# A change to a kernel

A Trainium2 kernel in raw Bass. Each change is traced through the code before it is run; then its result is given, and at the end why.

## The inputs

From the reference program:

~~~python
kernel_name = 'mk_seq_postln_d4_jaxref_r8_2ce64b'
~~~

The reference program's inputs, by name, type and shape:

~~~text
L0_attn_query: float32 [1, 2048, 128]
L0_attn_Wq: float32 [128, 128]
L0_attn_bq: float32 [128]
L0_attn_Wk: float32 [128, 128]
L0_attn_bk: float32 [128]
L0_attn_Wv: float32 [128, 128]
L0_attn_bv: float32 [128]
L0_attn_Wo: float32 [128, 128]
L0_attn_bo: float32 [128]
L0_ffn_router_w: float32 [8, 128]
L0_ffn_router_b: float32 [8]
L0_ffn_w1: float32 [8, 1024, 128]
L0_ffn_b1: float32 [8, 1024]
L0_ffn_w2: float32 [8, 128, 512]
L0_ffn_b2: float32 [8, 128]
L1_attn_Wq: float32 [128, 128]
L1_attn_bq: float32 [128]
L1_attn_Wk: float32 [128, 128]
L1_attn_bk: float32 [128]
L1_attn_Wv: float32 [128, 128]
L1_attn_bv: float32 [128]
L1_attn_Wo: float32 [128, 128]
L1_attn_bo: float32 [128]
L1_attn_decay_param: float32 []
L1_ffn_w1_w: float32 [512, 128]
L1_ffn_w1_s: float32 [512]
L1_ffn_w2_w: float32 [512, 128]
L1_ffn_w2_s: float32 [512]
L1_ffn_h1_w: float32 [512, 512]
L1_ffn_h1_s: float32 [512]
L1_ffn_h2_w: float32 [512, 512]
L1_ffn_h2_s: float32 [512]
L1_ffn_w3_w: float32 [128, 512]
L1_ffn_w3_s: float32 [128]
L2_attn_W_in: float32 [128, 256]
L2_attn_conv_x_w: float32 [4, 1, 128]
L2_attn_conv_x_b: float32 [128]
L2_attn_conv_z_w: float32 [4, 1, 128]
L2_attn_conv_z_b: float32 [128]
L2_attn_W_xdbl: float32 [128, 96]
L2_attn_W_dt: float32 [64, 128]
L2_attn_inv_dt: float32 [128]
L2_attn_D: float32 [128]
L2_attn_W_out: float32 [256, 128]
L2_attn_b_out: float32 [128]
L2_ffn_wqkv: float32 [2, 128, 1536]
L2_ffn_q_scale: float32 [2, 64]
L2_ffn_k_scale: float32 [2, 64]
L2_ffn_wo: float32 [2, 512, 128]
L2_ffn_ln_g: float32 [2, 128]
L2_ffn_ln_b: float32 [2, 128]
L2_ffn_w1: float32 [2, 128, 682]
L2_ffn_b1: float32 [2, 682]
L2_ffn_w2: float32 [2, 341, 128]
L2_ffn_b2: float32 [2, 128]
L3_attn_scaling: float32 [64]
L3_attn_qkv_w: float32 [1536, 128]
L3_attn_qkv_b: float32 [1536]
L3_attn_o_w: float32 [128, 1024]
L3_attn_o_b: float32 [128]
L3_ffn_w1_w: float32 [512, 128]
L3_ffn_w1_s: float32 [512]
L3_ffn_w2_w: float32 [512, 128]
L3_ffn_w2_s: float32 [512]
L3_ffn_h1_w: float32 [512, 512]
L3_ffn_h1_s: float32 [512]
L3_ffn_h2_w: float32 [512, 512]
L3_ffn_h2_s: float32 [512]
L3_ffn_w3_w: float32 [128, 512]
L3_ffn_w3_s: float32 [128]
~~~

## The kernel

This version passes the check below. Parts that the changes do not touch are left out, as marked.

~~~python
from contextlib import ExitStack
import numpy as np
import concourse.bass as bass
from concourse import mybir
F32 = mybir.dt.float32
BF16 = mybir.dt.bfloat16
F16 = mybir.dt.float16
I32 = mybir.dt.int32
U32 = mybir.dt.uint32
ALU = mybir.AluOpType
ACT = mybir.ActivationFunctionType
AX = mybir.AxisListType
T, P, NT, NB = 2048, 128, 16, 4
HID2 = 341
BLK3 = [(0, 128), (128, 128), (256, 85)]
SPEC = [
    ("ident", 128), ("bmask", 128), ("hmask", 16), ("sin", 16), ("cos", 16), ("ones", 128),
    ("b0", 384), ("bo0", 128), ("rb", 8), ("iota8", 8), ("mb1", 64), ("mb2", 128),
    ("l1bq", 1), ("l1bk", 1), ("l1bkv", 256), ("l1bo", 128), ("decay", 1), ("expn", 128), ("tri", 128),
    ("trow", 128), ("scol", 1),
    ("f1s1", 4), ("f1s2", 4), ("f1h1", 4), ("f1h2", 4), ("f1s3", 128),
    ("cxw", 4), ("czw", 4), ("cxb", 1), ("czb", 1), ("invdt", 1), ("Dp", 1), ("bout", 128), ("acol", 16),
    ("qks", 256), ("lg", 2), ("lb", 2), ("fb1", 12), ("fb2", 256),
    ("scal", 1), ("qb", 16), ("kb", 4), ("vb", 256), ("ob", 128),
    ("f3s1", 4), ("f3s2", 4), ("f3h1", 4), ("f3h2", 4), ("f3s3", 128),
]
OFF, NC = {}, 0
# ... lines 28 to 30 left out
BSPEC = [("identb", 128), ("maskS", 192), ("selB", 2048), ("selC", 2048)]
BOFF, NBC = {}, 0
# ... lines 33 to 35 left out
class Eng:
    def __init__(self, sem):
        self.sem, self.n, self.ops, self.seen = sem, 0, [], {}
    def wait(self, *after):
        for t in after:
            if t is None:
                continue
            if isinstance(t, list):
                self.wait(*t)
                continue
            sem, v = t
            if self.seen.get(id(sem), 0) < v:
                self.seen[id(sem)] = v
                self.ops.append(lambda e, s=sem, n=v: e.wait_ge(s, n))
    def run(self, fn, *after):
        self.wait(*after)
        self.ops.append(fn)
    def do(self, fn, *after):
        self.wait(*after)
        self.n += 1
        self.ops.append(lambda e: fn(e).then_inc(self.sem, 1))
        return (self.sem, self.n)
    @property
    def last(self):
        return (self.sem, self.n)
class Ring:
    def __init__(self, bufs):
        self.bufs, self.free, self.i = bufs, [[] for _ in bufs], 0
    def take(self):
        k = self.i % len(self.bufs)
        self.i += 1
        return k, self.bufs[k], self.free[k]
    def release(self, k, *tokens):
        self.free[k] = list(tokens)
def program(nc, A, out, upto=8):
    ctx = ExitStack()
    with ctx:
        def sb(name, shape, dt=F32):
            return ctx.enter_context(nc.sbuf_tensor(name, shape, dt))
        X = sb("X", [P, NT, P])
        XT = sb("XT", [P, T + 1])
        CB = sb("CB", [P, NC])
        CBB = sb("CBB", [P, NBC], BF16)
# ... lines 79 to 81 left out
        NWK = 20860
        WK = sb("WK", [P, NWK])
        WO2 = sb("WO2", [P, 256])
        XB = sb("XB", [P, 4, P])
        Y = sb("Y", [P, 2, 4, P])
        ST = sb("ST", [P, 2, 4, 6])
        MV = sb("MV", [P, 2, 4, 2])
        NR = sb("NR", [P, 3, 256])
        PS = ctx.enter_context(nc.psum_tensor("PS", [P, 8, 512], F32))
        eye = CB[:, OFF["ident"][0]:OFF["ident"][0] + 128]
        def c(name, a=0, b=None, p0=0, p1=P):
            o, w = OFF[name]
            return CB[p0:p1, o + a:o + (w if b is None else b)]
        def cb(name, a=0, b=None, p0=0, p1=P):
            o, w = BOFF[name]
            return CBB[p0:p1, o + a:o + (w if b is None else b)]
        def wk(off, n):
            assert off + n <= NWK, (off, n)
            return WK[:, off:off + n]
        def sem(name):
            return ctx.enter_context(nc.semaphore(name))
        pe, act, dve, pool, sp = (Eng(sem(f"s_{n}")) for n in ("pe", "act", "dve", "pool", "sp"))
        engines = [pe, act, dve, pool, sp]
        def mm(o, l, r, start, stop, *after, sig=False, skip=False):
            f = lambda e: e.matmul(o, l, r, start=start, stop=stop, skip_group_check=skip)
            return pe.do(f, *after) if sig else pe.run(f, *after)
        def tr(o, i, *after, sig=False):
            f = lambda e: e.transpose(o, i, eye)
            return pe.do(f, *after) if sig else pe.run(f, *after)
        def av(o, i, func, *after, bias=0.0, scale=1.0):
            return act.do(lambda e: e.activation(o, i, func, bias=bias, scale=scale), *after)
        def tt(eng, o, a, b, op, *after):
            return eng.do(lambda e: e.tensor_tensor(o, a, b, op), *after)
        def ts(eng, o, a, s1, s2, op0, op1, *after):
            if op1 is None:
                return eng.do(lambda e: e.tensor_scalar(o, a, s1, None, op0), *after)
            return eng.do(lambda e: e.tensor_scalar(o, a, s1, s2, op0, op1), *after)
        def stt(o, a, s, b, op0, op1, *after):
            return dve.do(lambda e: e.scalar_tensor_tensor(out=o, in0=a, scalar=s, in1=b, op0=op0, op1=op1), *after)
        def cp(eng, o, i, *after):
            return eng.do(lambda e: e.tensor_copy(o, i), *after)
        def red(o, i, op, *after, negate=None):
            return dve.do(lambda e: e.tensor_reduce(o, i, AX.X, op, negate=negate), *after)
        def ms(eng, o, v, *after):
            return eng.do(lambda e: e.memset(o, v), *after)
        def rcp(o, i, *after):
            return dve.do(lambda e: e.reciprocal(o, i), *after)
        def load(dst, src, *after):
            s = sem(f"s_ld{load.n}")
            load.n += 1
            sp.run(lambda e: e.dma_start(dst, src).then_inc(s, 16), *after)
            return (s, 16)
        load.n = 0
        def barrier():
            ends = [e.last for e in (pe, act, dve, pool) if e.n]
            for e in (pe, act, dve, pool):
                e.wait(ends)
            return ends
        def rsqrt(o, v, n, slot, *after):
            a, b = NR[:, 0, slot:slot + n], NR[:, 1, slot:slot + n]
            t = dve.do(lambda e: e.tensor_single_scalar(a.bitcast(I32), v.bitcast(I32), 1, ALU.logical_shift_right), *after)
            t = ts(dve, o.bitcast(I32), a.bitcast(I32), -1.0, 1597463007.0, ALU.mult, ALU.add, t)
            for _ in range(3):
                t = tt(dve, a, o, o, ALU.mult, t)
                t = stt(b, a, -0.5, v, ALU.mult, ALU.mult, t)
                t = stt(o, b, 1.5, o, ALU.add, ALU.mult, t)
            return t
        def bank(b, n=512, p0=0, p1=P):
            return PS[p0:p1, b, 0:n]
        x_keep = nc.dram_tensor("x_keep", (P, T), F32, kind="Internal").ap()
        c1 = OFF["rb"][0]
# ... lines 153 to 166 left out
        def transpose_x(banks, shifted=False):
            ring = Ring(banks)
            done = []
            for b in range(NB):
# ... lines 171 to 173 left out
                if not shifted:
                    if b % 2:
                        u = av(XT[:, b * 512:(b + 1) * 512], bank(bk), ACT.Copy, t)
                    else:
                        u = cp(dve, XT[:, b * 512:(b + 1) * 512], bank(bk), t)
                    done.append(u)
                    ring.release(k, u)
                else:
                    u = cp(dve, XT[0:64, b * 512:(b + 1) * 512], bank(bk, p1=64), t)
                    v = av(XT[64:128, b * 512 + 1:(b + 1) * 512 + 1], bank(bk, p0=64), ACT.Copy, t)
                    done.append([u, v])
                    ring.release(k, u, v)
            return done
        def ln_stats(slot, y, tok):
            for j in range(4):
                s = dve.do(lambda e, j=j: e.bn_stats(ST[:, slot, j, :], y[:, j, :]), tok)
            for j in range(4):
                a = dve.do(lambda e, j=j: e.bn_aggr(MV[:, slot, j, :], ST[:, slot, j, :]), s)
            return a
        def ln_scale(slot, n, tok):
            var = NR[:, 2, slot * 4:slot * 4 + 4 * n]
            rs = NR[:, 2, 16 + slot * 4:16 + slot * 4 + 4 * n]
            s = ts(dve, var.rearrange("p (s j) -> p s j", j=4), MV[:, slot:slot + n, :, 1], 1e-5, None, ALU.add, None, tok)
            return rs, rsqrt(rs, var, 4 * n, slot * 4, s)
        def ln_pre(b, src, src_tok, slot, bias=None):
            y = Y[:, slot, :, :]
            xs = X[:, 4 * b:4 * b + 4, :]
            t0 = tt(dve, y, src, xs, ALU.add, src_tok, state["x"], state.get(("y", slot)))
            t = t0
            if bias is not None:
                t = tt(dve, y, y, bias.unsqueeze(1).broadcast_to([P, 4, P]), ALU.add, t)
            return t0, ln_stats(slot, y, t)
        def ln_post(b0, n, slot, tok):
            rs, s = ln_scale(slot, n, tok)
            for i in range(n):
                for j in range(4):
                    u = ts(dve, X[:, 4 * (b0 + i) + j, :], Y[:, slot + i, j, :], MV[:, slot + i, j, 0:1], rs[:, 4 * i + j:4 * i + j + 1], ALU.subtract, ALU.mult, s)
                state[("y", slot + i)] = u
            return u
        def ln_block(b, src, src_tok, slot, bias=None, pair=True):
            t0, a = ln_pre(b, src, src_tok, slot, bias)
            if not pair:
                return t0, ln_post(b, 1, slot, a)
            return t0, ln_post(b - 1, 2, slot - 1, a) if slot else None
        def l0_attn():
            wqkv, wo = W2[:, 0:384], W2[:, 384:512]
            Q, K, V = wk(0, 2048).rearrange("p (t f) -> p t f", t=NT), wk(2048, 2048).rearrange("p (t f) -> p t f", t=NT), wk(4096, NT * 129).rearrange("p (t f) -> p t f", t=NT)
            o = 4096 + NT * 129
            TMP = [wk(o + i * 512, 512) for i in range(2)]
# ... lines 223 to 225 left out
            R = wk(o, 576).rearrange("p (s f) -> p s f", s=4)
            o += 576
            QT, CQT = wk(o, 2048), wk(o + 2048, 2048)
            o += 4096
            NUM = [wk(o + i * 288, 288) for i in range(2)]
            o += 576
            AO = wk(o, 2048).rearrange("p (t f) -> p t f", t=NT)
            o += 2048
            SM = [wk(o + i * 64, 64) for i in range(2)]
            o += 128
            AT = QT
            xt = transpose_x([0, 1])
            one = ms(pool, V[:, :, 128], 1.0)
            ring = Ring([2, 3])
            tmp, k4r = Ring(TMP), Ring(K4)
# ... lines 241 to 243 left out
            def first(t):
# ... lines 245 to 253 left out
                a = red(sm[:, 0:32], g, ALU.max, a)
                a = tt(dve, g, g, sm[:, 0:32].unsqueeze(2).broadcast_to([P, 32, 8]), ALU.subtract, a)
                mid[t] = (kt, g, av(qk, qk, ACT.Exp, a), v)
            def second(t):
# ... lines 258 to 265 left out
                qd.append(q_)
                kk, kb, kfree = k4r.take()
                sn, cs = c("sin", t, t + 1), c("cos", t, t + 1)
                ts(dve, kb[:, 0, :], K[:, t, :], sn, None, ALU.mult, None, k_, kfree)
                ts(dve, kb[:, 1, :], K[:, t, :], cs, None, ALU.mult, None, k_)
                a = ts(dve, K[:, t, :], K[:, t, :], -1.0, 1.0, ALU.mult, ALU.add, dve.last)
                ts(dve, kb[:, 2, :], K[:, t, :], sn, None, ALU.mult, None, a)
                a = ts(dve, kb[:, 3, :], K[:, t, :], cs, None, ALU.mult, None, a)
                for s in range(4):
                    m = mm(bank(4 + s, 129), kb[:, s, :], V[:, t, 0:129], t == 0, t == NT - 1, a, v, one, sig=(s == 3))
                k4r.release(kk, m)
                return m
# ... lines 278 to 301 left out
            for t in range(NT):
# ... lines 303 to 309 left out
                N = [nb[:, 0:144], nb[:, 144:288]]
                pieces = [ts(dve, N[i], PS[:, bk, 0:144], c("sin", t, t + 1), None, ALU.mult, None, m, nfree) for i, (k, bk, m) in enumerate(toks)]
                for i, (k, bk, m) in enumerate(toks):
                    pieces[i] = stt(N[i], PS[:, bk, 144:288], c("cos", t, t + 1), N[i], ALU.mult, ALU.add, pieces[i])
                    ring.release(k, pieces[i])
                n2 = nb.rearrange("p (b f) -> p b f", b=2)
# ... lines 316 to 323 left out
            ring = Ring([0, 1])
            last_q = pe.last
            ev = []
            for b in range(NB):
# ... lines 328 to 344 left out
        def l0_ffn():
            G = wk(0, 128).rearrange("p (t e) -> p t e", t=NT)
            GT = wk(128, 2048)
            ACC = wk(2176, 2048).rearrange("p (t f) -> p t f", t=NT)
            H = [wk(4224 + i * 2048, 2048).rearrange("p (k n) -> p k n", k=4) for i in range(2)]
            S1 = [wk(8320 + i * 512, 512) for i in range(3)]
            L = wk(9856, 128).rearrange("p (t e) -> p t e", t=NT)
            M8 = wk(9984, 128).rearrange("p (t e) -> p t e", t=NT)
            IX = wk(10112, 128).rearrange("p (t e) -> p t e", t=NT)
            IF = wk(10240, 128).rearrange("p (t e) -> p t e", t=NT)
            GW = wk(10368, 64).rearrange("p (s t) -> p s t", s=4)
# ... lines 356 to 364 left out
            for t in range(NT):
                b2 = dve.do(lambda e, t=t: e.max_index(IX[:, t, :].bitcast(U32), M8[:, t, :], L[:, t, :]), b)
            a = cp(dve, IF[:, :, :], IX[:, :, :].bitcast(U32), b2)
            g = tt(dve, GW[:, 0, :], M8[:, :, 1], M8[:, :, 0], ALU.subtract, b)
            g = av(GW[:, 1, :], GW[:, 0, :], ACT.Exp, g)
            g = ts(dve, GW[:, 2, :], GW[:, 1, :], 1.0, None, ALU.add, None, g)
# ... lines 371 to 378 left out
            for b_ in range(NB):
                k, bk, free = ring.take()
                for j in range(4):
                    m = tr(PS[0:8, bk, j * 128:(j + 1) * 128], G[:, 4 * b_ + j, :], g, a, free, sig=(j == 3))
                u = av(GT[0:8, b_ * 512:(b_ + 1) * 512], bank(bk, p1=8), ACT.Copy, m)
                ring.release(k, u)
                gt.append(u)
            accd = [None] * NT
            for b_ in range(NB):
                k, bk, free = ring.take()
                for j in range(4):
                    t = 4 * b_ + j
                    m = mm(PS[:, bk, j * 128:(j + 1) * 128], GT[0:8, t * 128:(t + 1) * 128], c("mb2", p1=8), True, True, gt[b_], free, sig=(j == 3))
                u = cp(dve, ACC[:, 4 * b_:4 * b_ + 4, :], PS[:, bk, :].rearrange("p (t f) -> p t f", t=4), m)
                ring.release(k, u)
                accd[b_] = u
# ... lines 395 to 401 left out
            pend = []
            def second(e, b_, kh, hb, hd):
                k, bk, free = oring.take()
                w2e = W0[:, 8192 + e * 512:8192 + (e + 1) * 512].rearrange("p (k f) -> p k f", k=4)
                for j in range(4):
                    for kb in range(4):
                        m = mm(PS[:, bk, j * 128:(j + 1) * 128], hb[:, kb, j * 128:(j + 1) * 128], w2e[:, kb, :], kb == 0, kb == 3,
                               hd, d_moe[e], free, sig=(kb == 3 and j == 3))
                hr.release(kh, m)
                for j in range(4):
                    t = 4 * b_ + j
                    u = stt(ACC[:, t, :], PS[:, bk, j * 128:(j + 1) * 128], G[:, t, e:e + 1], ACC[:, t, :], ALU.mult, ALU.add, m, accd[b_])
                accd[b_] = u
                oring.release(k, u)
            for e in range(8):
                for b_ in range(NB):
                    kh, hb, hfree = hr.take()
                    hd = []
                    for kb in range(4):
                        k1, b1, f1 = ring.take()
                        m1 = mm(bank(b1), W0[:, e * 1024 + kb * 128:e * 1024 + (kb + 1) * 128], XT[:, b_ * 512:(b_ + 1) * 512], True, True,
                                d_moe[e], xt, f1, sig=True)
                        k2, b2, f2 = ring.take()
                        m2 = mm(bank(b2), W0[:, e * 1024 + 512 + kb * 128:e * 1024 + 512 + (kb + 1) * 128], XT[:, b_ * 512:(b_ + 1) * 512], True, True,
                                f2, sig=True)
                        ks, s1, sf = s1r.take()
                        a = av(s1, bank(b1), ACT.Silu, m1, sf, bias=c("mb1", e * 8 + kb, e * 8 + kb + 1))
                        ring.release(k1, a)
                        h = stt(hb[:, kb, :], bank(b2), c("mb1", e * 8 + 4 + kb, e * 8 + 5 + kb), s1, ALU.add, ALU.mult, m2, a, hfree)
                        ring.release(k2, h)
                        s1r.release(ks, h)
                        hd.append(h)
                        if kb == 1 and pend:
                            second(*pend.pop())
                    pend.append((e, b_, kh, hb, hd))
            second(*pend.pop())
            for b_ in range(NB):
                t0, u = ln_block(b_, ACC[:, 4 * b_:4 * b_ + 4, :], accd[b_], b_ % 2)
            state["x"] = u
        def l1_attn():
            w = W2[:, 520:1032]
            QT, KT = wk(0, 2048), wk(2048, 2048)
            K, V = wk(4096, 2048).rearrange("p (t f) -> p t f", t=NT), wk(6144, 2048).rearrange("p (t f) -> p t f", t=NT)
            DT, QD = wk(8192, 128), wk(8320, 2048)
            DROW, SC = wk(10368, 128), wk(10496, 16)
            M = wk(10512, 128)
            PT = [wk(10640 + i * 128, 128) for i in range(2)]
            OT = wk(10896, 2048)
            TM = [wk(12944 + i * 512, 512) for i in range(4)]
# ... lines 451 to 468 left out
            tr_ = Ring(TM)
            qd, kd, kvd = [], [], []
            for b in range(NB):
                s_ = slice(b * 512, (b + 1) * 512)
# ... lines 473 to 482 left out
                a = ts(dve, tb, bank(bk), c("l1bk"), 0.0, ALU.add, ALU.min, m, tf)
                a2 = ts(dve, KT[:, s_], bank(bk), c("l1bk"), 0.0, ALU.add, ALU.max, m)
                ring.release(k, a2)
                a = av(tb, tb, ACT.Exp, a)
                a = tt(dve, KT[:, s_], KT[:, s_], tb, ALU.add, a, a2)
                tr_.release(kt, a)
                kd.append(a)
            for t in range(NT):
                k, bk, free = ring.take()
# ... lines 492 to 497 left out
                x1 = av(tb[:, 128:256], tb[:, 128:256], ACT.Exp, x1)
                x1 = stt(tb[:, 0:128], tb[:, 0:128], 0.0, tb[:, 128:256], ALU.max, ALU.add, x1)
                x1 = ts(dve, K[:, t, :], tb[:, 0:128], SC[:, 6:7], None, ALU.mult, None, x1, d3)
                tr_.release(kt, x1)
# ... lines 502 to 504 left out
            ptr = Ring(PT)
            md = ms(dve, M, 0.0)
            od = []
            for t in range(NT):
                s_ = slice(t * 128, (t + 1) * 128)
                k, bk, free = ring.take()
                m = mm(bank(bk, 128), KT[:, s_], QT[:, s_], True, True, qd, kd, kvd, free, sig=True)
                kp, pb_, pf = ptr.take()
                a = tt(dve, pb_, bank(bk, 128), DT, ALU.mult, m, d1, pf)
# ... lines 514 to 522 left out
                m2 = mm(bank(bk, 128), K[:, t, :], V[:, t, :], True, True, free, sig=True)
                md = stt(M, M, SC[:, 7:8], bank(bk, 128), ALU.mult, ALU.add, m2, m, d4, md)
                ring3.release(k, md)
            ring = Ring([6, 7])
# ... lines 527 to 534 left out
        def tern(W, loaded, f):
# ... lines 536 to 545 left out
            for b in range(NB):
                s_ = slice(b * 512, (b + 1) * 512)
                for ob in range(4):
# ... lines 549 to 555 left out
                    ring.release(k1, a)
                    h = stt(H1[:, ob, s_], bank(b2), c(f + "s2", ob, ob + 1), s1, ALU.mult, ALU.mult, m2, a)
                    ring.release(k2, h)
                    s1r.release(ks, h)
                    hd[b].append(h)
            src, dst = H1, H2
            for wl, sc in ((h1, f + "h1"), (h2, f + "h2")):
                nd = [[] for _ in range(NB)]
                for b in range(NB):
                    s_ = slice(b * 512, (b + 1) * 512)
                    for ob in range(4):
                        k, bk, free = ring.take()
                        for kb in range(4):
                            m = mm(bank(bk), wl[:, kb, ob * 128:(ob + 1) * 128], src[:, kb, s_], kb == 0, kb == 3, hd[b], free, sig=(kb == 3))
                        a = av(dst[:, ob, s_], bank(bk), ACT.Gelu, m, hd[b], scale=c(sc, ob, ob + 1))
                        ring.release(k, a)
# ... lines 572 to 574 left out
            for b in range(NB):
                k, bk, free = ring.take()
                for j in range(4):
                    t = 4 * b + j
                    for kb in range(4):
                        m = mm(PS[:, bk, j * 128:(j + 1) * 128], src[:, kb, t * 128:(t + 1) * 128], w3[:, kb, :], kb == 0, kb == 3, hd[b], free, sig=(kb == 3 and j == 3))
                p3 = PS[:, bk, :].rearrange("p (t f) -> p t f", t=4)
                a = tt(dve, XB[:, :, :], p3, c(f + "s3").unsqueeze(1).broadcast_to([P, 4, P]), ALU.mult, m, state.get("xb"))
# ... lines 583 to 586 left out
        def mamba():
            w_in, w_x, w_dt = W2[:, 1032:1288], W2[:, 1288:1384], W2[0:64, 1384:1512]
            PX, PZ = wk(0, 2051), wk(2051, 2051)
            o = 4102
            U, ZS = wk(o, 2048), wk(o + 2048, 2048)
            DE, DU = wk(0, 2048), wk(2048, 2048)
            LOW = wk(o + 4096, 2048)
            YA = LOW
            SPL = wk(o + 6144, 1024).bitcast(BF16)
            o += 7168
            RB = [wk(o + i * 2048, 2048) for i in range(4)]
            xt = transpose_x([0, 1])
            z = [ms(dve, PX[:, 0:1], 0.0), ms(dve, PX[:, 2049:2051], 0.0), ms(dve, PZ[:, 0:1], 0.0), ms(dve, PZ[:, 2049:2051], 0.0)]
            zs = ms(pool, SPL[96:128, :], 0.0)
            ring = Ring([2, 3, 4, 5])
            cd = []
# ... lines 603 to 609 left out
            for src, wn, bn, dst, tmp in ((PX, "cxw", "cxb", U, RB[0]), (PZ, "czw", "czb", ZS, RB[1])):
                a = ts(dve, tmp, src[:, 0:T], c(wn, 0, 1), None, ALU.mult, None, cd, z)
                for j in range(1, 4):
                    a = stt(tmp, src[:, j:j + T], c(wn, j, j + 1), tmp, ALU.mult, ALU.add, a)
                if src is PX:
                    ud = av(dst, tmp, ACT.Silu, a, bias=c(bn))
                else:
                    zd = av(dst, tmp, ACT.Silu, a, bias=c(bn))
            conv_end = a
            BC = []
            ring = Ring([2, 3, 4, 5])
            for b in range(NB):
# ... lines 622 to 628 left out
                p32 = RB[2][0:32, s_]
                a = cp(dve, SPL[0:32, s_], PS[0:32, bk, :], m)
                r = tt(dve, p32, PS[0:32, bk, :], SPL[0:32, s_], ALU.subtract, a)
                ring.release(k, r)
                a = cp(dve, SPL[32:64, s_], p32, r)
                pm = RB[3][0:32, s_]
                a = cp(dve, pm, SPL[32:64, s_], a)
                a = tt(dve, p32, p32, pm, ALU.subtract, a)
                a = cp(dve, SPL[64:96, s_], p32, a)
                BC.append([a, l])
            dd = []
# ... lines 640 to 642 left out
            for b in range(NB):
                s_ = slice(b * 512, (b + 1) * 512)
                k, bk, free = ring.take()
                m = mm(bank(bk), w_dt, LOW[0:64, s_], True, True, BC[b], free, sig=True)
                a = av(E1[:, s_], bank(bk), ACT.Abs, m, iv, bias=inv2)
                r = ts(dve, DE[:, s_], bank(bk), inv2, 0.0, ALU.add, ALU.max, a, conv_end)
                ring.release(k, a, r)
# ... lines 650 to 654 left out
            dl = tt(dve, DU, DE, U, ALU.mult, a)
            ya = ts(pool, YA, U, c("Dp"), None, ALU.mult, None, BC, dd, ud, zs)
            ra, rh = Ring(RB[0:2]), Ring(RB[2:4])
            for r_ in (ra, rh):
# ... lines 659 to 664 left out
            for n in range(16):
                ka, da, fa = ra.take()
                e_ = av(da, DE, ACT.Exp, dl, fa, scale=-float(n + 1))
                kh, hb, fh = rh.take()
                for b in range(NB):
                    s_ = slice(b * 512, (b + 1) * 512)
                    k, bk, free = rB.take()
                    m = mm(bank(bk), cb("selB", n * 128, (n + 1) * 128), SPL[:, s_], True, True, BC, zs, d_cbb, free, sig=True)
                    w_ = tt(dve, hb[:, s_], DU[:, s_], bank(bk), ALU.mult, m, fh)
                    rB.release(k, w_)
                s = dve.do(lambda e, hb=hb, da=da: e.tensor_tensor_scan(hb, da, hb, 0.0, ALU.mult, ALU.add), e_, w_)
                ra.release(ka, s)
                for b in range(NB):
                    s_ = slice(b * 512, (b + 1) * 512)
                    k, bk, free = rC.take()
                    m = mm(bank(bk), cb("selC", n * 128, (n + 1) * 128), SPL[:, s_], True, True, free, sig=True)
                    w_ = tt(dve, hb[:, s_], hb[:, s_], bank(bk), ALU.mult, m, s)
                    rC.release(k, w_)
                ya = tt(pool, YA, YA, hb, ALU.add, w_, ya)
                rh.release(kh, ya)
            ring = Ring([0, 1])
            wo = A_wout
# ... lines 687 to 698 left out
        def local_layer(l):
# ... lines 700 to 705 left out
            def take(n):
                o[0] += n
                return wk(o[0] - n, n)
            CT = take(2048).rearrange("p (t s d) -> p t s d", t=NT, s=2)
            SN = take(2048).rearrange("p (t s d) -> p t s d", t=NT, s=2)
            QK = [take(1024) for _ in range(2)]
            RO = [take(1024) for _ in range(2)]
            PB = take(1024)
            VV = [take(520).rearrange("p (h d) -> p h d", h=8) for _ in range(5)]
            QT = [take(512).rearrange("p (h n) -> p h n", h=4) for _ in range(2)]
            KZ = [take(1024).rearrange("p (h n) -> p h n", h=8) for _ in range(2)]
            PX = take(1536).rearrange("p (h n) -> p h n", h=8)
            PT = [take(1536).rearrange("p (h n) -> p h n", h=8) for _ in range(2)]
            O, OTT = take(512), take(512)
            SS, RS_ = take(32), take(32)
            NM = [take(8) for _ in range(2)]
            DEN = take(8)
            tab = W1[:, 2560:5632].rearrange("p (s c t d) -> p s c t d", s=2, c=3, t=NT)
            td = None
            for s in range(2):
                for hf in range(2):
                    sc = c("qks", l * 128 + s * 64 + hf * 32, l * 128 + s * 64 + hf * 32 + 32).unsqueeze(1).broadcast_to([P, NT, 32])
                    td = tt(pool, CT[:, :, s, hf * 32:hf * 32 + 32], tab[:, s, 0, :, :], sc, ALU.mult, d_l3w, td)
                    oh = 1 - hf
                    td = tt(pool, SN[:, :, s, oh * 32:oh * 32 + 32], tab[:, s, 2 if oh == 0 else 1, :, :], sc, ALU.mult, td)
            zz = [ms(dve, k_[:, :, :], 0.0) for k_ in KZ] + [ms(dve, p_[0:64, :, 128:192], 0.0) for p_ in PT]
            zv = [ms(dve, v_[:, :, 64], 1.0) for v_ in VV]
            if l == 0:
                state["kept"] = load(x_keep, X[:, :, :].rearrange("p t f -> p (t f)"), state["x"])
            z0 = ms(dve, XT[64:128, 0:1], 0.0)
            xt = transpose_x([0, 1], shifted=True)
            ra = Ring([0, 2, 4, 6])
# ... lines 738 to 742 left out
            def s0(t):
                d = tl[t]
                s_ = slice(t * 128, (t + 1) * 128)
                xd = [z0, xt[t // 4], xt[max(t * 128 - 1, 0) // 512]]
                k, bk, free = ra.take()
                mm(bank(bk), XT[:, s_], wqkv[:, 0:512], True, True, d_l2, xd, free)
                m = mm(bank(bk + 1), XT[:, s_], wqkv[:, 512:1024], True, True, sig=True)
                kq, qb_, qf = qkr.take()
                a = av(qb_.rearrange("p (b n) -> p b n", b=2), PS[:, bk:bk + 2, :], ACT.Copy, m, qf)
                ra.release(k, a)
                d["qk"] = (kq, qb_, a)
# ... lines 754 to 766 left out
            def s0v(t):
# ... lines 768 to 780 left out
                p5 = PB.rearrange("p (s h f d) -> p s h f d", s=2, h=8, f=2)
                for hf in range(2):
                    w_ = tt(pool, p5[:, :, :, hf, :], q5[:, :, :, 1 - hf, :],
                            SN[:, t, :, hf * 32:hf * 32 + 32].unsqueeze(2).broadcast_to([P, 2, 8, 32]), ALU.mult, g, td, hold["PB"])
                qkr.release(kq, w_, v)
                d["half"] = [w_, v]
            def s0w(t):
                d = tl[t]
                rbuf = d["ro"][1]
                r = tt(dve, rbuf, rbuf, PB, ALU.add, d["half"])
                hold["PB"] = r
                d["rot"] = r
# ... lines 793 to 808 left out
            def s2(t, hg):
# ... lines 810 to 824 left out
                for i in range(4):
                    h = hg * 4 + i
                    c0 = (i % 2) * 192
                    a = av(PX[:, h, lo:192], PS[:, bk + i // 2, c0 + lo:c0 + 192], ACT.Exp, r, hold["PX"], bias=nm[:, h:h + 1])
                ra.release(k, a)
                d[("p", hg)] = a
# ... lines 831 to 871 left out
            def s6(t):
                d = tl[t]
                k, bk, free = ra.take()
                for j in range(4):
                    m = tr(PS[:, bk, j * 128:(j + 1) * 128], O[:, j * 128:(j + 1) * 128], d["o"], free, sig=(j == 3))
                hold["O"] = m
                d["ott"] = (k, bk, av(OTT, bank(bk), ACT.Copy, m, hold["OTT"]))
            def s7(t):
                k, bk, a = tl[t]["ott"]
                for j in range(4):
                    m = mm(bank(bk + 1, 128), OTT[:, j * 128:(j + 1) * 128], wo[:, j, :], j == 0, j == 3, a, sig=(j == 3))
                hold["OTT"] = m
                x = tt(dve, X[:, t, :], X[:, t, :], bank(bk + 1, 128), ALU.add, m, xt, state["kept"])
                ra.release(k, x)
                state["x"] = x
# ... lines 887 to 910 left out
            HN = wk(0, 2048)
            FH = [wk(2048 + i * 1536, 1536).rearrange("p (k n) -> p k n", k=3) for i in range(2)]
            GE = [wk(5120 + i * 512, 512) for i in range(3)]
# ... lines 914 to 916 left out
            for b0 in (0, 2):
# ... lines 918 to 927 left out
                for sl in range(2):
                    k, bk = held[sl]
                    for j in range(4):
                        u = ts(dve, Y[:, sl, j, :], PS[:, bk, j * 128:(j + 1) * 128], MV[:, sl, j, 0:1], rs[:, 4 * sl + j:4 * sl + j + 1], ALU.subtract, ALU.mult, s, state.get(("y", sl)))
                    r2.release(k, u)
                    state[("y", sl)] = u
                for sl in range(2):
# ... lines 935 to 938 left out
                    state[("y", sl)] = m
                    a = av(HN[:, b * 512:(b + 1) * 512], bank(bk), ACT.Identity, m, scale=c("lg", l, l + 1), bias=c("lb", l, l + 1))
                    r3.release(k, a)
                    hnd.append(a)
            if l == 1:
                X5 = wk(8192, 2048)
                d_ = load(X5, x_keep, state["kept"], pe.last, act.last, dve.last, pool.last)
                state["x"] = tt(pool, X[:, :, :], X[:, :, :], X5.rearrange("p (t f) -> p t f", t=NT), ALU.add, d_, xt)
            ring, ger, fhr, oring = Ring([4, 5, 2, 3]), Ring(GE), Ring(FH), Ring([0, 1])
            for i in range(4):
# ... lines 949 to 951 left out
            for b in range(NB):
                s_ = slice(b * 512, (b + 1) * 512)
                kf, fb, ff = fhr.take()
                hd = []
                for kb, (off, w_) in enumerate(BLK3):
                    k1, b1, f1 = ring.take()
                    m1 = mm(bank(b1, p1=w_), w1[:, HID2 + off:HID2 + off + w_], HN[:, s_], True, True, hnd[b], f1, sig=True)
                    k2, b2, f2 = ring.take()
                    m2 = mm(bank(b2, p1=w_), w1[:, off:off + w_], HN[:, s_], True, True, f2, sig=True)
                    kg, ge, gf = ger.take()
                    a = av(ge[0:w_, :], bank(b1, p1=w_), ACT.Gelu, m1, gf, bias=c("fb1", l * 6 + 3 + kb, l * 6 + 4 + kb, p1=w_))
                    ring.release(k1, a)
                    h = stt(fb[0:w_, kb, :], bank(b2, p1=w_), c("fb1", l * 6 + kb, l * 6 + kb + 1, p1=w_), ge[0:w_, :], ALU.add, ALU.mult, m2, a, ff)
                    ring.release(k2, h)
                    ger.release(kg, h)
                    hd.append(h)
                k, bk, free = oring.take()
                for j in range(4):
                    for kb, (off, w_) in enumerate(BLK3):
                        m = mm(PS[:, bk, j * 128:(j + 1) * 128], fb[0:w_, kb, j * 128:(j + 1) * 128], w2[0:w_, kb, :], kb == 0, kb == 2, hd, free, sig=(j == 3 and kb == 2))
                fhr.release(kf, m)
                pv = PS[:, bk, :].rearrange("p (t f) -> p t f", t=4)
                if l == 0:
                    xs = X[:, 4 * b:4 * b + 4, :]
                    u = tt(dve, xs, pv, xs, ALU.add, m, state["x"])
                    oring.release(k, u)
                    u = tt(dve, xs, xs, c("fb2", 0, 128).unsqueeze(1).broadcast_to([P, 4, P]), ALU.add, u)
                else:
                    t0, u = ln_block(b, pv, m, b % 2, c("fb2", 128, 256))
                    oring.release(k, t0)
            state["x"] = u
        def l3_attn():
            wq, wkv, ow = W1[:, 0:1024], W1[:, 1024:1536], W1[:, 1536:2560].rearrange("p (k f) -> p k f", k=8)
            K1 = wk(0, 4096).bitcast(F16).rearrange("p (g n) -> p g n", g=4)
            K2 = wk(4096, 4096).bitcast(F16).rearrange("p (g n) -> p g n", g=4)
            OT = wk(8192, 4096).rearrange("p (h n) -> p h n", h=8)
            PTB = [wk(12288 + i * 512, 512) for i in range(6)]
            OU = wk(19456, 512)
            QF = [wk(15360 + i * 512, 512) for i in range(2)]
            RC = XB[:, :, :].rearrange("p t f -> p (t f)")
            V = W0[:, 0:4096].rearrange("p (t g d) -> p t g d", t=NT, g=4)
            AC = [W0[:, 4096 + i * 512:4608 + i * 512] for i in range(4)]
            Q1 = [wk(16384 + i * 256, 256).bitcast(F16) for i in range(6)]
            Q2 = [wk(17920 + i * 256, 256).bitcast(F16) for i in range(6)]
            SC, QBS = NR[:, 0, 64:80], NR[:, 0, 80:96]
            PM = [NR[:, 1, 64 + i * 16:80 + i * 16].rearrange("p (t h s) -> p t h s", t=4, h=2) for i in range(2)]
            NM = [NR[:, 1, 128 + i * 4:132 + i * 4].bitcast(BF16).rearrange("p (t h) -> p t h", h=2) for i in range(2)]
            PICK = NR[64:66, 0, 96:98]
            xt = transpose_x([0, 1])
            a = ts(dve, SC[:, 0:1], c("scal"), -1.0, None, ALU.mult, None)
            a = tt(dve, SC[:, 1:2], SC[:, 0:1], c("scal"), ALU.min, a)
            a = av(SC[:, 2:3], SC[:, 1:2], ACT.Exp, a)
            a = ts(dve, SC[:, 2:3], SC[:, 2:3], 1.0, None, ALU.add, None, a)
            a = av(SC[:, 3:4], SC[:, 2:3], ACT.Ln, a)
            a = ts(dve, SC[:, 4:5], c("scal"), 0.0, SC[:, 3:4], ALU.max, ALU.add, a)
            scd = ts(dve, SC[:, 5:6], SC[:, 4:5], 8.0 * 1.442695041, None, ALU.mult, None, a)
            scale = SC[:, 5:6]
            qbd = ts(dve, QBS, c("qb"), scale, None, ALU.mult, None, scd)
            zq = [ms(dve, q_[64:128, :], 0.0) for q_ in Q2]
            pick = ts(dve, PICK, eye[64:66, 64:66], 1.0 / 64, None, ALU.mult, None)
            WQ2, WK2 = W1[:, 2560:4608], W1[:, 4608:5120]
            wd = [cp(dve, WK2.rearrange("p (h a d) -> p h a d", a=2, d=64), wkv[:, 0:256].rearrange("p (h d) -> p h d", d=64).unsqueeze(2).broadcast_to([P, 4, 2, 64]), d_l3w),
                  cp(pool, WQ2.rearrange("p (h a d) -> p h a d", a=2, d=64), wq.rearrange("p (h d) -> p h d", d=64).unsqueeze(2).broadcast_to([P, 16, 2, 64]), d_l3w)]
            ring = Ring([2, 3, 4, 5])
            kd = [[] for _ in range(4)]
            for g in range(4):
                wk2 = WK2[:, g * 128:(g + 1) * 128]
                for b in range(NB):
                    s_ = slice(b * 512, (b + 1) * 512)
                    k, bk, free = ring.take()
                    m = mm(bank(bk), wk2, XT[:, s_], True, True, wd, xt[b], free, sig=True)
                    a = av(K2[:, g, s_], bank(bk), ACT.Identity, m, bias=c("kb", g, g + 1))
                    a2 = stt(K1[64:128, g, s_], bank(bk, p0=64), c("kb", g, g + 1, p0=64), K2[64:128, g, s_], ALU.add, ALU.subtract, a)
                    ring.release(k, a2)
                    a3 = cp(dve, K1[0:64, g, s_], K2[0:64, g, s_], a)
                    z = ms(dve, K2[64:128, g, s_], 0.0, a2)
                    kd[g] += [a, a2, a3, ms(dve, K2[64:66, g, s_], 64.0, z)]
            vd = []
            for t in range(NT):
                k, bk, free = ring.take()
                m = mm(bank(bk, 256), XT[:, t * 128:(t + 1) * 128], wkv[:, 256:512], True, True, free, sig=True)
                a = tt(dve, V[:, t, :, :], PS[:, bk, 0:256].rearrange("p (g d) -> p g d", g=4), c("vb").rearrange("p (g d) -> p g d", g=4), ALU.add, m)
                ring.release(k, a)
                vd.append(a)
            setup = [e.last for e in (act, dve, pool)]
            mr, sr, orr, misc = Ring([0, 2]), Ring([4, 5]), Ring([6]), Ring([7])
            nmr = [None, None]
            qr = [Ring([0, 1, 2]), Ring([3, 4, 5])]
            ptr, acr = Ring(PTB), Ring(AC)
            rcf = {"rc": None, "ot": None}
            jobs = [(b, pr) for b in range(NB) for pr in range(8)]
            info = {}
            qff = [None, None]
            def prefetch(job):
                b, pr = job
                g = pr // 2
                slot = pr % 2
                d = {"q": [None, None]}
                info[job] = d
                def qproj(i):
                    h = 2 * pr + i
                    k, bk, free = misc.take()
                    w_ = WQ2[:, h * 128:(h + 1) * 128]
                    m = mm(bank(bk), w_, XT[:, b * 512:(b + 1) * 512], True, True, xt, free, setup, sig=True)
                    kq, qi, qf = qr[i].take()
                    a = av(Q1[qi], bank(bk), ACT.Identity, m, qf, qbd, scd, scale=scale, bias=QBS[:, h:h + 1])
                    a1 = av(QF[i][0:64, :], bank(bk, p1=64), ACT.Identity, qff[i], scale=scale[0:64, :], bias=QBS[0:64, h:h + 1])
                    misc.release(k, a1)
                    a2 = tt(dve, Q2[qi][0:64, :], QF[i][0:64, :], Q1[qi][0:64, :], ALU.subtract, a1, zq[-1], qf)
                    qff[i] = a2
                    d["q"][i] = (kq, qi, a, a2)
                def maxes(i, t, hf):
                    _, qi, a, _ = d["q"][i]
                    k, bk, free = mr.take()
                    for n in range(2):
                        o_ = hf * 1024 + n * 512
                        m = mm(bank(bk + n), Q1[qi][:, t * 128:(t + 1) * 128], K1[:, g, o_:o_ + 512], True, True, a, kd[g], free, setup, sig=(n == 1))
                    r = red(PM[slot][:, t, i, hf:hf + 1], PS[:, bk:bk + 2, :].rearrange("p b n -> p (b n)"), ALU.max, m)
                    mr.release(k, r)
                    d[("m", i)] = r
                def rowmax():
                    d["nm"] = red(NM[slot], PM[slot], ALU.max, d[("m", 0)], d[("m", 1)], nmr[slot], negate=True)
                def row():
                    r = d["nm"]
                    k, bk, free = misc.take()
                    for t in range(4):
                        m = mm(PS[64:66, bk, t * 128:(t + 1) * 128], NM[slot][:, t, :], cb("identb"), True, True, r, free, sig=(t == 3))
                    nmr[slot] = m
                    for i in range(2):
                        kq, qi, a, a2 = d["q"][i]
                        u = av(Q2[qi][64:66, :], PS[64:66, bk, :], ACT.Copy, m, zq, pick, scale=PICK[:, i:i + 1])
                        d[("r", i)] = [u, a, a2]
                    misc.release(k, u)
                steps = [lambda: qproj(0), lambda: qproj(1)]
                for t in range(4):
                    for hf in range(2):
                        for i in range(2):
                            steps.append(lambda i=i, t=t, hf=hf: maxes(i, t, hf))
                steps += [rowmax, row]
                return steps
            def finish(b):
                h = {}
                def product(j):
                    if not j:
                        h["bank"] = misc.take()
                    k, bk, free = h["bank"]
                    for pr in range(8):
                        m = mm(PS[:, bk, j * 128:(j + 1) * 128], OT[:, pr, j * 128:(j + 1) * 128], ow[:, pr, :], pr == 0, pr == 7, rcf["otd"], free, sig=(j == 3 and pr == 7))
                    rcf["ot"] = m
                def norm():
                    k, bk, _ = h["bank"]
                    t0, u = ln_block(b, PS[:, bk, :].rearrange("p (t f) -> p t f", t=4), rcf["ot"], b % 2, c("ob"), pair=False)
                    misc.release(k, t0)
                    state["x2"] = u
                return [lambda: product(0), lambda: product(1), lambda: product(2), lambda: product(3), norm]
            def divide(pr, ac, acd, ou):
                h = {}
                def den():
                    h["bank"] = misc.take()
                    k, bk, free = h["bank"]
                    for i in range(2):
                        h["m"] = mm(PS[64 * i:64 * i + 64, bk, :], c("ones", 0, 64), ac[i][1], True, True, acd[i], free, sig=True)
                        acr.release(ac[i][0], h["m"])
                def part(j):
                    k, bk, _ = h["bank"]
                    s_ = slice(j * 128, (j + 1) * 128)
                    r = rcp(RC[:, s_], PS[:, bk, s_], h["m"])
                    if j == 3:
                        misc.release(k, r)
                    r = tt(dve, OT[:, pr, s_], OU[:, s_], RC[:, s_], ALU.mult, r, ou, rcf["ot"])
                    rcf["rc"] = rcf["otd"] = r
                return [den, lambda: part(0), lambda: part(1), lambda: part(2), lambda: part(3)]
            prep = [prefetch(j) for j in jobs] + [[], []]
            for s in prep[0] + prep[1][:10]:
                s()
            del prep[1][:10]
            PREP = {6: (0, 1), 7: (0, 1), 8: (0,), 9: (0, 1), 10: (1,), 11: (1,), 12: (1, 1), 13: (1,), 14: (1,), 15: (1,)}
            TAIL = (1, 2, 3, 4, 5, 11, 12, 13, 14, 15)
            tail = []
            for ji, job in enumerate(jobs):
                b, pr = job
                g = pr // 2
                d = info[job]
                ko, ob, of = orr.take()
                ac = [acr.take() for _ in range(2)]
                acd = [None, None]
                pend = None
                def pv(kt, pts):
                    for i, (kp, p_, a) in enumerate(pts):
                        m = mm(PS[64 * i:64 * i + 64, ob, :], V[:, kt, g, :], p_, kt == 0, kt == 15, a, vd[kt], of, sig=True)
                        eng = pool if i else dve
                        if kt == 0:
                            u = cp(eng, ac[i][1], p_, a, ac[i][2], pool.last)
                        else:
                            u = tt(eng, ac[i][1], ac[i][1], p_, ALU.add, a, acd[i])
                        acd[i] = u
                        ptr.release(kp, m, u)
                    return m
                for kt in range(NT):
                    pts = []
                    for i in range(2):
                        kq, qi, a, _ = d["q"][i]
                        k, bk, free = sr.take()
                        s_ = slice(kt * 128, (kt + 1) * 128)
                        mm(bank(bk), K1[:, g, s_], Q1[qi], True, False, d[("r", i)], kd[g], free)
                        m = mm(bank(bk), K2[:, g, s_], Q2[qi], False, True, sig=True)
                        if kt == NT - 1:
                            qr[i].release(kq, m)
                        kp, p_, pf = ptr.take()
                        a = av(p_, bank(bk), ACT.Exp, m, pf, scale=1.0 / 64)
                        sr.release(k, a)
                        pts.append((kp, p_, a))
                    if pend:
                        pv(*pend)
                    pend = (kt, pts)
                    n1, n2 = prep[ji + 1], prep[ji + 2]
                    for todo in PREP.get(kt, (0,)):
                        todo = (n1, n2)[todo]
                        if todo:
                            todo.pop(0)()
                    if kt in TAIL and tail:
                        tail.pop(0)()
# ... lines 1174 to 1188 left out
        dve.wait(d_cb)
        pool.wait(d_cb)
        for i_, ph in enumerate(phases[:upto]):
            ph()
            ends = barrier()
            if i_ == 0:
                for e in (pe, act, dve, pool):
                    e.wait(d_cb2)
            if i_ == 1:
# ... lines 1198 to 1206 left out
        def _(eng):
            for op in sp.ops:
                op(eng)
        @block.tensor
        def _(eng):
            for op in pe.ops:
                op(eng)
        @block.scalar
        def _(eng):
            for op in act.ops:
                op(eng)
        @block.vector
        def _(eng):
            for op in dve.ops:
                op(eng)
        @block.gpsimd
        def _(eng):
            for op in pool.ops:
                op(eng)
def cols(v):
    return np.ascontiguousarray(v.reshape(-1, P).T)
def rows(v):
    return np.broadcast_to(v.reshape(1, -1), (P, v.size))
def tall(a):
    k = a.shape[0] // P
    return np.ascontiguousarray(a.reshape(k, P, -1).transpose(1, 0, 2).reshape(P, -1))
def pad_rows(a, n=P):
    o = np.zeros((n,) + a.shape[1:], a.dtype)
    o[:a.shape[0]] = a
    return o
def twice(a):
    return np.concatenate([a, a], 0)
def lay_out(i):
# ... lines 1240 to 1283 left out
    s["qb"] = twice(qb[:1024].reshape(16, 64).T)
    s["kb"] = twice(qb[1024:1280].reshape(4, 64).T)
    s["vb"] = rows(qb[1280:])
    s["ob"] = rows(i["L3_attn_o_b"])
# ... lines 1288 to 1327 left out
def kernel(**inputs):
    import concourse.bacc as _bacc
    from concourse.bass_utils import run_bass_kernel_spmd as _run
    arrays = lay_out({k: np.asarray(v) for k, v in inputs.items()})
    nc = _bacc.Bacc("TRN2", target_bir_lowering=False, num_devices=1)
    aps = {k: nc.dram_tensor(f"in_{k}", v.shape, mybir.dt.from_np(v.dtype), kind="ExternalInput").ap() for k, v in arrays.items()}
    out = nc.dram_tensor("out_0", (T, P), F32, kind="ExternalOutput").ap()
    program(nc, aps, out)
    r = _run(nc, [{f"in_{k}": v for k, v in arrays.items()}], core_ids=[0])
    return r.results[0]["out_0"].reshape(1, T, P)
~~~

## The check

Each version is built for the chip and then run in the instruction-level simulator with its race detector on. The run must end, and the outputs must be finite and agree with the reference within bounds. A version can fail by a data race, a semaphore race, a deadlock, NaN or inf, wrong values, a read of memory that it has not written, or a refusal by the build. The simulator fills memory that was never written with NaN and refuses most reads of bytes that still belong to an earlier tile.

## Change 1, to the kernel above

~~~diff
--- before.py
+++ after.py
@@ -1013,19 +1013,23 @@
             wd = [cp(dve, WK2.rearrange("p (h a d) -> p h a d", a=2, d=64), wkv[:, 0:256].rearrange("p (h d) -> p h d", d=64).unsqueeze(2).broadcast_to([P, 4, 2, 64]), d_l3w),
                   cp(pool, WQ2.rearrange("p (h a d) -> p h a d", a=2, d=64), wq.rearrange("p (h d) -> p h d", d=64).unsqueeze(2).broadcast_to([P, 16, 2, 64]), d_l3w)]
             ring = Ring([2, 3, 4, 5])
-            kd = [[] for _ in range(4)]
+            khr = Ring([PTB[0].bitcast(F16)[:, 0:512], PTB[1].bitcast(F16)[:, 0:512]])
+            k2z = ms(pool, K2[64:128, :, :], 0.0, pool.last)
+            k2z = ms(pool, K2[64:66, :, :], 64.0, k2z)
+            kd = [[k2z] for _ in range(4)]
             for g in range(4):
                 wk2 = WK2[:, g * 128:(g + 1) * 128]
                 for b in range(NB):
                     s_ = slice(b * 512, (b + 1) * 512)
                     k, bk, free = ring.take()
                     m = mm(bank(bk), wk2, XT[:, s_], True, True, wd, xt[b], free, sig=True)
-                    a = av(K2[:, g, s_], bank(bk), ACT.Identity, m, bias=c("kb", g, g + 1))
-                    a2 = stt(K1[64:128, g, s_], bank(bk, p0=64), c("kb", g, g + 1, p0=64), K2[64:128, g, s_], ALU.add, ALU.subtract, a)
+                    kh, hb, hf = khr.take()
+                    a = av(K2[0:64, g, s_], bank(bk, p1=64), ACT.Identity, m, bias=c("kb", g, g + 1, p1=64))
+                    a1 = av(hb[64:128, :], bank(bk, p0=64), ACT.Identity, hf, bias=c("kb", g, g + 1, p0=64))
+                    a2 = stt(K1[64:128, g, s_], bank(bk, p0=64), c("kb", g, g + 1, p0=64), hb[64:128, :], ALU.add, ALU.subtract, a1)
                     ring.release(k, a2)
-                    a3 = cp(dve, K1[0:64, g, s_], K2[0:64, g, s_], a)
-                    z = ms(dve, K2[64:128, g, s_], 0.0, a2)
-                    kd[g] += [a, a2, a3, ms(dve, K2[64:66, g, s_], 64.0, z)]
+                    khr.release(kh, a2)
+                    kd[g] += [a2, cp(dve, K1[0:64, g, s_], K2[0:64, g, s_], a)]
             vd = []
             for t in range(NT):
                 k, bk, free = ring.take()
@@ -1125,7 +1129,7 @@
             for s in prep[0] + prep[1][:10]:
                 s()
             del prep[1][:10]
-            PREP = {6: (0, 1), 7: (0, 1), 8: (0,), 9: (0, 1), 10: (1,), 11: (1,), 12: (1, 1), 13: (1,), 14: (1,), 15: (1,)}
+            PREP = {6: (0,), 7: (0, 1), 8: (0, 1), 9: (1,), 10: (0, 1), 11: (1,0), 12: (1, 1), 13: (1,), 14: (1,), 15: (1,)}
             TAIL = (1, 2, 3, 4, 5, 11, 12, 13, 14, 15)
             tail = []
             for ji, job in enumerate(jobs):
~~~

### Trace

1. The diff, hunk by hunk.
- Hunk 1a: adds ring `khr` of two F16 views `[128, 512]` over the first 1024 bytes of `PTB[0]` (WK 12288..12543) and `PTB[1]` (WK 12800..13055).
- Hunk 1b: two GpSimd memsets, `K2[64:128, :, :]` to 0.0 and `K2[64:66, :, :]` to 64.0; token `k2z` (on `s_pool`) seeds each `kd[g]`.
- Hunk 1c: the ScalarE evacuation splits into `a` (partitions 0..63 into `K2`) and `a1` (partitions 64..127 into `hb`); `a2` reads `hb`; the VectorE memsets `z` and the 64.0 one go; `a` leaves `kd[g]`. Banks 2..5.
- Hunk 2: `PREP` changes which prefetch list is popped at kt 6 and 8..11.

2. GpSimd memsets. Both targets are SBUF, start partition 64. The first waits on `pool.last`, the `WQ2` copy; the second waits on `k2z`. The Trainium skill, GPSIMD Engine Reference, warns that consecutive Pool instructions are no barrier between cores, and these explicit waits cover that. Earlier users of WK 4096..8191 are behind `barrier()`. No other instruction writes `K2[64:128]` now, and the score matmuls wait on `kd[g]`, which holds `k2z`.

3. Key loop, with A0 the ScalarE count before it. Trip n gives `a` = A0+2n+1 and `a1` = A0+2n+2. Trip 0: bank 2, `hb` 0, `hf` empty. Trip 1: bank 3, `hb` 1. Trip 2: bank 4, `hb` 0, `a1` waits on `a2` of trip 0. Trip 15: bank 5, `hb` 1, waits on `a2` of trip 13. `a1` carries no `m`, but the `wait_ge` for `m` sits before `a` in the same instruction stream. Does `a2` collide with ScalarE in the bank? It waits for `s_act` to reach `a1`'s count, which includes `a`'s increment, so both reads have ended. `ring.release(k, a2)` then covers all three readers. `hb[64:128]` is written by `a1` before `a2` reads it, and both SBUF inputs of `a2` start at partition 64.

4. Dropped waits. `kd[g]` loses `a`, but keeps the copy `cp(dve, K1[0:64...], K2[0:64...], a)`, which completes only after `a`. Later reuse of `PTB[0]`, `PTB[1]` by the Exp: it waits on its score matmul, which waits on `kd[0]`; TensorE has also waited on `setup`, whose `dve.last` is past every `a2`. The values match the old ones: `hb` holds the same F16 high part. Hunk 1 shows no fault.

5. `PREP` counts. Each list has 2 + 16 + 2 = 20 steps: indices 0, 1 are `qproj`, 2..17 `maxes`, 18 `rowmax`, 19 `row`. n1 pops, old: kt 0..5, 6, 7, 8, 9 = 10. New: kt 0..5, 6, 7, 8, 10, 11 = 11. n2 pops, old: 6, 7, 9, 10, 11, 12, 12, 13, 14, 15 = 10. New: 7, 8, 9, 10, 11, 12, 12, 13, 14, 15 = 10. Is the eleventh n1 pop a fault? n1 enters with 10 steps (indices 10..19), so it empties at kt 10 and `if todo:` skips kt 11. For the last jobs the lists are `[]`.

6. New placement. n1: `maxes` at kt 0..7, `rowmax` at kt 8, `row` at kt 10 (old: 9). n2: `qproj(0)` kt 7, `qproj(1)` kt 8 (old: 6, 7), `maxes` from kt 9 as before. The old order was n1 `row` then n2's first `maxes` at kt 9. Now n2's first `maxes` comes before n1's `row`.

7. Do they share a buffer? `slot = pr % 2`; jobs ji+1 and ji+2 have opposite parity, also across a `b` boundary (pr 7, then 0). At ji = 0, `row` of job 1 reads `NM[1]`, and `maxes` of job 2 writes `PM[0]`. `PM[0]` was last read by `rowmax` of job 0. Its completion reaches the new reduce through `row` of job 0 (TensorE waits on `d["nm"]`) and the later matmul `m`. For a middle job, `rowmax` of job ji ran at kt 8 and its `row` at kt 10 of the previous iteration, ahead on TensorE of these matmuls. `nmr[slot]` still guards `NM`.

8. Q ring. `qr[i]` has three buffers; job ji+2 takes the slot of job ji−1, released at kt 15 of iteration ji−1. The token exists before kt 7. `row` writes `Q2[qi][64:66]` of job ji+1, and `d[("r", i)]` is set at kt 10, before iteration ji+1 reads it.

9. Bank 7, `misc = Ring([7])`. `take()` returns `self.free[k]` as it stands, so a take between another user's take and release gets a stale token. Holders over several kt: `divide` takes in `den` and releases in `part(3)`; `finish` takes in `product(0)` and releases in `norm`. Within a kt, the `PREP` steps run before the tail step. `TAIL` offers kt 1..5 and 11..15, five steps each. The lines that fill `tail` (1174 to 1188) are left out. Either group of five printed steps fits one window: take at kt 1, release at kt 5, or take at kt 11, release at kt 15. The new `misc` users are at kt 7, 8 and 10, all between the windows. Each takes and releases inside one step.

10. Chain on bank 7 in one iteration: release at kt 5 (`r` of `part(3)`, or `t0`); `qproj(0)` at kt 7 waits on it and releases `a1`; `qproj(1)` at kt 8 waits on that; `row` at kt 10 waits on the second `a1` and releases `u`, the later of two ScalarE copies, whose count covers both; the take at kt 11 waits on `u`. At kt 11 the entries `(1,0)` run one `maxes` on `mr` banks 0..3 and an empty n1. Had `row` fallen at kt 11 it would still precede the tail step.

11. `maxes` index 2 at kt 9 needs `d["q"][0]` (set at kt 7); index 3 at kt 10 needs `d["q"][1]` (set at kt 8). Both exist. At kt 10 `row` then `maxes` are issued; `row` waits on `rowmax` from kt 8 and `a1` from kt 8. Every token names an instruction emitted earlier in program order, so no wait cycle can form.

12. Stationary and moving reads in `maxes`: `K1[:, g, :]` waits on `kd[g]` and `setup`, covering `a2` (upper half) and the copy (lower half). `Q1[qi]` waits on `a`.

13. Weighing. No fault follows from the printed lines. The riskiest new accesses are `row`'s write to bank 7 at kt 10, closed by `free` from `misc.release(k, a1)` and by `misc.release(k, u)` before kt 11, and the reuse of `hb`, closed by `khr.release(kh, a2)`. The remaining doubt is the unseen filling of `tail` and the builder's treatment of an 8192-element F16 memset on GpSimd, on which the Trainium skill does not say. The version is expected to pass.

Verdict before the run: it passes the check (chance of passing: 85 in 100).

### Result

The version passed the check.

## Why change 1 passed

A near version failed with a data race:

~~~text
RaceCondition: Serialization hazard (Pool instruction with Q7 core 4 writing SBUF partitions 64-79 then Pool instruction with Q7 core 0 writing SBUF partitions 64-79): the earlier instruction is Pool instruction #106 and engine Pool is only synchronized with Pool instructions through #105 when the current instruction issues; two Q7 cores both reading, or both writing, the same 16 SBUF partitions at the same time can corrupt data and hang the Pool engine (seen on trn2 hardware). Make the Pool engine wait for the earlier instruction's completion before it issues the current one.
Earlier instruction:
[cut]
~~~

From that version to this one:

~~~diff
--- before.py
+++ after.py
@@ -1015,5 +1015,5 @@
             ring = Ring([2, 3, 4, 5])
             khr = Ring([PTB[0].bitcast(F16)[:, 0:512], PTB[1].bitcast(F16)[:, 0:512]])
-            k2z = ms(pool, K2[64:128, :, :], 0.0)
+            k2z = ms(pool, K2[64:128, :, :], 0.0, pool.last)
             k2z = ms(pool, K2[64:66, :, :], 64.0, k2z)
             kd = [[k2z] for _ in range(4)]
~~~

The weak spot is the new GpSimd memset `ms(pool, K2[64:128, :, :], 0.0, pool.last)`. The GpSimd instruction before it is the copy into `WQ2`, over all 128 partitions. Q7 cores are counted from the operand's start partition, so core 4 writes partitions 64-79 in the copy and core 0 writes them in the memset.

The deciding rule comes from the message: two Q7 cores both writing the same 16 partitions at once can corrupt data and hang Pool. The tensors need not overlap: `WQ2` lies in `W1`, `K2` in `WK`. The Trainium skill, GPSIMD Engine Reference, adds that consecutive Pool instructions are no barrier between cores.

The near version lacked `pool.last`, so Pool was synchronized only through #105 while #106 could still run. The message is cut; #106 is likely the `WQ2` copy. Here `pool.last` is that copy's token, so the memset waits for its completion.

The mirror case follows: the next printed Pool instruction, `cp(eng, ac[i][1], p_, a, ac[i][2], pool.last)`, starts at partition 0 and waits on `pool.last`, then the second memset. The kernel before the change had no such memset here. This version on a chip: not run.

The trace in hindsight. Step 2 decided it: it named the wait on `pool.last`. It gave only the general warning about cores and missed the mechanism, core 4 against core 0 on partitions 64-79 with disjoint bytes. It also left the Pool instruction after the memsets unchecked. Step 13 ranked bank 7 and `hb` above this access.



Steps 9 and 10 rested on the left-out lines that fill `tail`. The pass settles both doubts of step 13 for the build and the simulator: bank 7 showed no race, and the 8192-element F16 memset was accepted.

To carry over. When a change adds a GpSimd instruction whose operand starts at another partition than its neighbours on that engine, check that it waits for the previous Pool instruction to complete and that the next one waits for it, even where the tensors share no bytes.
